# A change to a kernel

A Trainium2 kernel in raw Bass. Each change is traced through the code before it is run; then its result is given, and at the end why.

## The inputs

From the reference program:

~~~python
kernel_name = 'mk_sandwich_d1_jaxref_r8_a41854'
_drawn_inputs = setup_inputs
def setup_inputs(seed: int=0):
    np.random.seed(seed)
    _w = jnp.asarray
    def _L0_attn_setup():
        import jax, jax.numpy as jnp
        import numpy as np
        from jax import lax
        D_MODEL = 128
        STATE_DIM = 64
        BATCH = 4
        SEQ_LEN = 1024
        def _cayley_eigenvalues(a_params, n):
            half = n // 2
            a_full = jnp.zeros((n,), dtype=a_params.dtype)
            a_full = a_full.at[1:half + 1].set(a_params)
            a_full = a_full.at[half + 1:].set(-a_params[::-1][:n - half - 1])
            a_hat = jnp.fft.fft(a_full)
            omega = jnp.imag(a_hat)
            ones = jnp.ones_like(omega)
            num = lax.complex(ones, -omega)
            den = lax.complex(ones, omega)
            return num / den
        key = jax.random.key(seed)
        k1, k2, k3, k4 = jax.random.split(key, 4)
        u = jax.random.normal(k1, (BATCH, SEQ_LEN, D_MODEL), dtype=jnp.float32)
        a_params = jax.random.normal(k2, (STATE_DIM // 2,), dtype=jnp.float32) * 0.1
        B_w = jax.random.normal(k3, (STATE_DIM, D_MODEL), dtype=jnp.float32) / np.sqrt(D_MODEL)
        C_w = jax.random.normal(k4, (D_MODEL, STATE_DIM), dtype=jnp.float32) / np.sqrt(STATE_DIM)
        D = jnp.ones((D_MODEL,), dtype=jnp.float32)
        return {'u': u, 'a_params': a_params, 'B_w': B_w, 'C_w': C_w, 'D': D}
    _L0_attn_in = _L0_attn_setup()
    def _L0_ffn_setup():
        import jax, jax.numpy as jnp
        import numpy as np
        B, S, H = (2, 128, 128)
        E, F = (8, 512)
        GATE_TEMP = 0.1
        key = jax.random.key(seed)
        ks = jax.random.split(key, 6)
        s_h = 1.0 / np.sqrt(H)
        s_f = 1.0 / np.sqrt(F)
        return {'hidden_states': jax.random.normal(ks[0], (B, S, H), dtype=jnp.float32), 'w_router': jax.random.normal(ks[1], (H, E), dtype=jnp.float32) * s_h, 'w_gating': jax.random.normal(ks[2], (H, E), dtype=jnp.float32) * s_h, 'w_gate': jax.random.normal(ks[3], (E, H, F), dtype=jnp.float32) * s_h, 'w_up': jax.random.normal(ks[4], (E, H, F), dtype=jnp.float32) * s_h, 'w_down': jax.random.normal(ks[5], (E, F, H), dtype=jnp.float32) * s_f}
    _L0_ffn_in = _L0_ffn_setup()
    _d = {'L0_attn_u': _L0_attn_in['u'], 'L0_attn_a_params': _L0_attn_in['a_params'], 'L0_attn_B_w': _L0_attn_in['B_w'], 'L0_attn_C_w': _L0_attn_in['C_w'], 'L0_attn_D': _L0_attn_in['D'], 'L0_ffn_w_router': _L0_ffn_in['w_router'], 'L0_ffn_w_gating': _L0_ffn_in['w_gating'], 'L0_ffn_w_gate': _L0_ffn_in['w_gate'], 'L0_ffn_w_up': _L0_ffn_in['w_up'], 'L0_ffn_w_down': _L0_ffn_in['w_down']}
    _x0 = _d['L0_attn_u']
    _d['L0_attn_u'] = jax.random.normal(jax.random.fold_in(jax.random.key(seed), 1), (16, 512, 128), dtype=_x0.dtype)
    del _x0
    return _d
def setup_inputs(seed=0):
    import zlib
    import numpy as np
    out = dict(_drawn_inputs(seed))
    spreads = {'L0_attn_D': (1.0, 0.2)}
    factors = {}
    for name, (base, spread) in spreads.items():
        noise = np.random.default_rng([zlib.crc32(name.encode()), seed]).standard_normal(out[name].shape)
        drawn = base * np.exp(spread * noise) if base else spread * noise
        out[name] = jnp.asarray(drawn.astype(out[name].dtype))
    for name, factor in factors.items():
        out[name] = (out[name] * factor).astype(out[name].dtype)
    return out
~~~

## The kernel

This version passes the check below. Parts that the changes do not touch are left out, as marked.

~~~python
from contextlib import ExitStack
import numpy as np
import concourse.bass as bass
from concourse import mybir
P = 128
NCHUNK, SEQ, D = 16, 512, 128
NT = SEQ // P
NS = 64
E, F = 8, 512
NB = F // P
UNITS = E * NB
WCOLS = 3 * F
LAG = 3
RING = 4
GATE_SHARP = 10.0
AHEAD = 4
PIECES = WCOLS // F
X_AT = {"load_x": 0, "stats_x": 4, "norm_x": 5, "scale_x_a": 8, "scale_x_b": 9, "block_x": 10, "hi_x": 16, "du": 17,
        "lo_x": 17, "bu": 18, "enter": 19, "scan": 21, "leave": 22, "hi_w": 24, "lo_w": 25, "c": 27, "y": 28, "block_y": 30}
Y_AT = {"stats_y": 6, "norm_y": 7, "z_a": 10, "z_b": 11, "residual": 12, "stats_x1": 14, "norm_x1": 15, "scale_x1_a": 18,
        "scale_x1_b": 19, "block_xe": 20, "hi_xe": 25, "lo_xe": 26, "logits": 28, "softmax": 29, "peak": 30, "silus": 31}
FIRST_X_AT = {"scale_x_a": 0, "scale_x_b": 1, "turn_x": 3, "hi_x": 4, "du": 4, "lo_x": 4, "bu": 6, "enter": 7, "scan": 7,
              "leave": 9, "hi_w": 10, "lo_w": 10, "c": 12, "y": 13}
FIRST_Y_AT = {"turn_y": 14, "stats_y": 14, "norm_y": 15, "z_a": 17, "z_b": 18, "residual": 19, "stats_x1": 20, "norm_x1": 21,
              "scale_x1_a": 24, "scale_x1_b": 25, "turn_xe": 26, "hi_xe": 27, "lo_xe": 27, "logits": 28, "softmax": 29,
              "peak": 30, "silus": 31}
SECOND_X_AT = {"stats_x": 5, "norm_x": 6, "scale_x_a": 9, "scale_x_b": 10, "block_x": 12, "hi_x": 18, "du": 19, "lo_x": 19,
               "bu": 20, "enter": 21, "scan": 22, "leave": 23, "hi_w": 25, "lo_w": 26, "c": 28, "y": 29, "block_y": 30}
OWN_AT = {"exps": 0, "products": 1, "weights": 2}
FIRST_OWN_AT = {"softmax": 1, "peak": 2, "silus": 3, "exps": 4, "products": 5, "weights": 6, "weigh": 10}
FIN_AT = {"fin_turn": 7, "fin_stats": 12, "fin_norm": 13, "fin_a": 21, "fin_b": 22, "fin_add": 23}
def stages(b):
    if b == 0:
        return [(1, FIRST_X_AT), (1, FIRST_Y_AT), (2, SECOND_X_AT)]
    return [(c, at) for c, at in ((b + 1, Y_AT), (b + 2, X_AT)) if c < NCHUNK]
LN_EPS = 1e-5
MIX_EPS = 1e-9
HALF = SEQ // 2
WARM = (7, 3)
LATE_SPLITS = (3, 4, 6, 8, 10, 12, 14, 16, 17, 18, 20, 22)
SMALL = 32
PROJ = P + D + 2 * E
STORED = 16 * (D // SMALL)
X1S = 3
POOL_LO = (1, 3)
def on_pool(k):
    return k % 4 in POOL_LO
N_POOL_LO = sum(on_pool(k) for k in range(UNITS))
N_DVE_LO = UNITS - N_POOL_LO
def lo_count(k):
    return sum(on_pool(j) == on_pool(k) for j in range(k + 1))
def build(nc, x_in, proj_in, a_in, sines_in, d_in, wgate_in, wup_in, wdown_in, out):
    f32, f32r = mybir.dt.float32, mybir.dt.float32r
    ALU, ACT, AX = mybir.AluOpType, mybir.ActivationFunctionType, mybir.AxisListType
# ... lines 55 to 57 left out
    out_dram = nc.dram_tensor("out_scratch", [SEQ, D], f32, kind="Internal").ap()
    cw_dram = nc.dram_tensor("cw_scratch", [2, E, SEQ], f32, kind="Internal").ap()
    xn_dram = nc.dram_tensor("xn_scratch", [D, SEQ], f32, kind="Internal").ap()
    y_dram = nc.dram_tensor("y_scratch", [SEQ, D], f32, kind="Internal").ap()
    xe_dram = nc.dram_tensor("xe_scratch", [D, SEQ], f32, kind="Internal").ap()
    with ExitStack() as ctx:
        def sb(name, shape, dt=f32):
            return ctx.enter_context(nc.sbuf_tensor(name, shape, dt))
        def ps(name):
            return ctx.enter_context(nc.psum_tensor(name, [P, SEQ], f32))
        def sem(name):
            return ctx.enter_context(nc.semaphore(name))
# ... lines 70 to 81 left out
        cw_b = sb("cw_b", [P, 4, SEQ])
        y_part = sb("y_part", [P, 2, SEQ])
        acc = sb("acc", [P, 2, SEQ])
        act_hi, act_lo = sb("act_hi", [P, SEQ], f32r), sb("act_lo", [P, SEQ], f32r)
        x_sb, xn = sb("x_sb", [P, 2, NT, D]), sb("xn", [P, NT, D])
        y_sb = sb("y_sb", [P, SEQ])
        v_sb, sum_sb = sb("v_sb", [P, SEQ]), sb("sum_sb", [P, SEQ])
        x1 = sb("x1", [P, X1S, NT, D])
        o_sb = sb("o_sb", [P, NT, D])
        acc_t, ffn = sb("acc_t", [P, SEQ]), sb("ffn", [P, NT, D])
        trig = sb("trig", [P, SEQ])
        mix_t, feat, y_tok = sb("mix_t", [P, SEQ]), sb("feat", [P, SEQ]), sb("y_tok", [P, NT, D])
        proj_hi, proj_lo = sb("proj_hi", [P, P + D], f32r), sb("proj_lo", [P, P + D], f32r)
        router = sb("router", [P, 2, 2 * E], f32r)
        minus = sb("minus", [P, P], f32r)
        a_col, sines = sb("a_col", [NS // 2, 1]), sb("sines", [NS // 2, P])
        d_col = sb("d_col", [P, 1])
        ang = sb("ang", [P, 8])
        low = sb("low", [P, 2, SMALL + 1])
        high = sb("high", [P, 2, 4])
        stats, mv = sb("stats", [P, NT, 6]), sb("mv", [P, NT, 2])
        var_eps, rstd, shift = sb("var_eps", [P, NT]), sb("rstd", [P, NT]), sb("shift", [P, NT])
        lg, e_neg, e_pos = (sb(n, [P, NT, 2, E]) for n in ("lg", "e_neg", "e_pos"))
        gmax, gsum = sb("gmax", [P, NT, 2]), sb("gsum", [P, NT, 2])
        pr, psum_, den = sb("pr", [P, NT, E]), sb("psum_", [P, NT]), sb("den", [P, NT])
# ... lines 107 to 112 left out
        m_ps = ps("m_ps")
        n_ps = ps("n_ps")
        angle_loaded, small_loaded, out_free = sem("angle_loaded"), sem("small_loaded"), sem("out_free")
        x_loaded = [sem("x_loaded0"), sem("x_loaded1")]
        w_loaded = [sem("w_loaded0"), sem("w_loaded1")]
        w_hi_done, w_lo_done = sem("w_hi_done"), sem("w_lo_done")
        const_ready = sem("const_ready")
        proj_split, omega_ready, trig_link, trig_ready = sem("proj_split"), sem("omega_ready"), sem("trig_link"), sem("trig_ready")
        cw_stored, cw_spread = sem("cw_stored"), [sem(f"cw_spread{i}") for i in range(4)]
        mix_link, stat_ready, norm_link, fin_stat, fin_norm = sem("mix_link"), sem("stat_ready"), sem("norm_link"), sem("fin_stat"), sem("fin_norm")
        soft_link = sem("soft_link")
        var_ready, rstd_ready = sem("var_ready"), sem("rstd_ready")
        xn_ready, xn_turned = sem("xn_ready"), sem("xn_turned")
        act_hi_ready, act_lo_ready, du_ready = sem("act_hi_ready"), sem("act_lo_ready"), sem("du_ready")
        bu_ready, w_ready, mixed_ready, y_ready = sem("bu_ready"), sem("w_ready"), sem("mixed_ready"), sem("y_ready")
        y_turned, shift_ready, z_ready, x1_ready = sem("y_turned"), sem("shift_ready"), sem("z_ready"), sem("x1_ready")
        x1_shift_ready = sem("x1_shift_ready")
        xe_turned, xe_hi_ready, xe_lo_ready = sem("xe_turned"), sem("xe_hi_ready"), sem("xe_lo_ready")
        logits_ready, raw_read, lg_ready, silus_ready = sem("logits_ready"), sem("raw_read"), sem("lg_ready"), sem("silus_ready")
        cw_ready, cw_t_ready, gate_scaled = sem("cw_ready"), sem("cw_t_ready"), sem("gate_scaled")
        x_stat, x_link, x_rstd, x1n_ready = sem("x_stat"), sem("x_link"), sem("x_rstd"), sem("x1n_ready")
        x_blocked, x_stored, xt_loaded = sem("x_blocked"), sem("x_stored"), sem("xt_loaded")
        y_blocked, y_stored, y_loaded = sem("y_blocked"), sem("y_stored"), sem("y_loaded")
        xe_blocked, xe_stored, xet_loaded = sem("xe_blocked"), sem("xe_stored"), sem("xet_loaded")
        xn_tile, z_tile, x1_tile, fin_tile = sem("xn_tile"), sem("z_tile"), sem("x1_tile"), sem("fin_tile")
        w_half, x_copied = sem("w_half"), sem("x_copied")
# ... lines 139 to 148 left out
        SOFT_LINKS, ADDS = 8, E - 1
        def for_chunks(body):
            for c in range(NCHUNK):
                body(c, c % 2, c == 0, c == NCHUNK - 1)
# ... lines 153 to 155 left out
            def load_x(c):
                if c >= 2:
                    sp.wait_ge(x1_ready, c - 1)
                sp.dma_start(x_sb[:, c % 2], x_tok[c]).then_inc(x_loaded[c % 2], 16)
# ... lines 160 to 169 left out
            def store_cw(c, par):
                sp.wait_ge(cw_t_ready, c + 1)
                sp.dma_start(cw_dram[par], cw_t[0:E, :]).then_inc(cw_stored, 16)
            def spread_cw(c, par, e, first):
                if e == 0:
                    sp.wait_ge(cw_stored, 16 * (c + 1))
                if not (first and e < 4):
                    sp.wait_ge(part_ready, E * c + e - 3)
                row = cw_dram[par, e:e + 1, :].broadcast_to([P, SEQ])
                sp.dma_start(cw_b[:, e % 4, :], row).then_inc(cw_spread[e % 4], 16)
            def to_tokens(dram, src, done):
                blocks = dram.rearrange("(b c) (a r) -> a c b r", c=SMALL, r=SMALL)
                for a in range(D // SMALL):
                    sp.dma_start(blocks[a], src[a * SMALL:(a + 1) * SMALL, :].rearrange("c (b r) -> c b r", r=SMALL)
                                 ).then_inc(done, 16)
            def to_features(dram, src, done):
                blocks = dram.rearrange("(a r) (j b c) -> b r j a c", r=SMALL, j=NT, c=SMALL)
                for b in range(P // SMALL):
                    sp.dma_start(blocks[b], src[b * SMALL:(b + 1) * SMALL, :].rearrange("r (j a c) -> r j a c", j=NT, c=SMALL)
                                 ).then_inc(done, 16)
            def store_fin(c):
                sp.wait_ge(fin_turned, c + 1)
                if c > 0:
                    sp.wait_ge(fin_loaded, 16 * c)
                to_tokens(out_dram, acc_t, fin_stored)
            def load_fin(c):
                sp.wait_ge(fin_stored, STORED * (c + 1))
                if c > 0:
                    sp.wait_ge(fin_z, c)
                sp.dma_start(ffn[:], out_dram.rearrange("(j p) d -> p j d", p=P)).then_inc(fin_loaded, 16)
            def store_x_blocks(c):
                sp.wait_ge(x_blocked, c - 1)
                if c > 2:
                    sp.wait_ge(xt_loaded, 16 * (c - 2))
                to_features(xn_dram, mix_t, x_stored)
# ... lines 205 to 212 left out
            def store_y_blocks(c):
                sp.wait_ge(y_blocked, c - 1)
                if c > 2:
                    sp.wait_ge(y_loaded, 16 * (c - 2))
                to_tokens(y_dram, mix_t, y_stored)
            def load_y_tok(c):
                sp.wait_ge(y_stored, STORED * (c - 1))
                sp.wait_ge(z_ready, c)
                sp.dma_start(y_tok[:], y_dram.rearrange("(j p) d -> p j d", p=P)).then_inc(y_loaded, 16)
            def store_xe_blocks(c):
                sp.wait_ge(xe_blocked, c - 1)
                if c > 2:
                    sp.wait_ge(xet_loaded, 16 * (c - 2))
                to_features(xe_dram, acc_t, xe_stored)
            def load_xe_feat(c):
                sp.wait_ge(xe_stored, STORED * (c - 1))
                if c + 1 < NCHUNK:
                    sp.wait_ge(act_lo_ready, 2 * c + 1)
                    sp.wait_ge(du_ready, c + 2)
                sp.dma_start(feat[:], xe_dram).then_inc(xet_loaded, 16)
            def store_out(c):
                sp.wait_ge(fin_ready, c + 1)
                sp.dma_start(out_tok[c], o_sb[:]).then_inc(out_free, 16)
# ... lines 236 to 279 left out
        def _(pe):
            def exact(dst, w_h, w_l, x_h, x_l, start=True, stop=True):
                nc.tensor.matmul(dst, w_h, x_h, start=start, stop=False)
                nc.tensor.matmul(dst, w_h, x_l, start=False, stop=False)
                return nc.tensor.matmul(dst, w_l, x_h, start=False, stop=stop)
            def turn(dst, src):
                for j in range(NT):
                    last = nc.tensor.transpose(dst[:, j * P:(j + 1) * P], src(j), ident[:])
                return last
            def make_lo(n):
# ... lines 290 to 294 left out
                nc.tensor.matmul(dst[:], ident[:], stage[:, e % 2, cols], start=True, stop=False)
                nc.tensor.matmul(dst[:], minus[:], w_hi[:, e, cols], start=False, stop=True).then_inc(lo_made, 1)
            def early_turn_x():
                pe.wait_ge(xn_ready, 1)
                turn(n_ps, lambda j: xn[:, j, :]).then_inc(xn_turned, 1)
            def early_bu():
                pe.wait_ge(small_loaded, 32)
                pe.wait_ge(trig_link, 1)
                pe.wait_ge(x_copied, 1)
                nc.tensor.matmul(m_ps[:], proj[:, 0:P], hid[:, 0, :], start=True, stop=True).then_inc(bu_ready, 1)
            def early_c():
                pe.wait_ge(w_half, 1)
                nc.tensor.matmul(m_ps[:, 0:HALF], proj[:, P:P + D], v_sb[:, 0:HALF], start=True,
                                 stop=True).then_inc(half_mixed, 1)
                pe.wait_ge(w_ready, 1)
                nc.tensor.matmul(g_ps[1][:, 0:HALF], proj[:, P:P + D], v_sb[:, HALF:], start=True,
                                 stop=True).then_inc(mixed_ready, 1)
            def early_turn_y():
                pe.wait_ge(y_half, 1)
                nc.tensor.transpose(n_ps[:, 0:P], y_sb[:, 0:P], ident[:])
                nc.tensor.transpose(n_ps[:, P:2 * P], y_sb[:, P:2 * P], ident[:]).then_inc(y_half_turned, 1)
                pe.wait_ge(y_ready, 1)
                nc.tensor.transpose(u_ps[1][:, 0:P], y_sb[:, 2 * P:3 * P], ident[:])
                nc.tensor.transpose(u_ps[1][:, P:2 * P], y_sb[:, 3 * P:], ident[:]).then_inc(y_turned, 1)
            def early_turn_xe():
                pe.wait_ge(xn_tile, 1)
                nc.tensor.transpose(n_ps[:, 0:P], xn[:, 0, :], ident[:])
                pe.wait_ge(xn_tile, 2)
                nc.tensor.transpose(n_ps[:, P:2 * P], xn[:, 1, :], ident[:]).then_inc(xe_half_turned, 1)
                pe.wait_ge(x1n_ready, 1)
                nc.tensor.transpose(u_ps[1][:, 0:P], xn[:, 2, :], ident[:])
                nc.tensor.transpose(u_ps[1][:, P:2 * P], xn[:, 3, :], ident[:]).then_inc(xe_turned, 1)
            def keep_warm(n):
                for i in range(n):
                    last = nc.tensor.matmul(y_ps[1][:, 0:2 * P].rearrange("p (a b) -> p a b", a=2), ident[:],
                                            ident[:].unsqueeze(1).broadcast_to([P, 2, P]), start=True, stop=True)
                return last
            def mix_bu(c):
                pe.wait_ge(y_ready, c)
                pe.wait_ge(act_hi_ready, 2 * c - 1)
                pe.wait_ge(act_lo_ready, 2 * c - 1)
                exact(m_ps[:], proj_hi[:, 0:P], proj_lo[:, 0:P], act_hi[:], act_lo[:]).then_inc(bu_ready, 1)
            def mix_c(c):
                pe.wait_ge(act_hi_ready, 2 * c)
                pe.wait_ge(act_lo_ready, 2 * c)
                exact(m_ps[:], proj_hi[:, P:P + D], proj_lo[:, P:P + D], act_hi[:], act_lo[:]).then_inc(mixed_ready, 1)
            def first_turn_x():
                pe.wait_ge(xn_ready, 2)
                pe.wait_ge(raw_read, 1)
                turn(n_ps, lambda j: xn[:, j, :]).then_inc(xn_turned, 1)
            def first_turn_y():
                pe.wait_ge(y_ready, 2)
                turn(n_ps, lambda j: y_sb[:, j * P:(j + 1) * P]).then_inc(y_turned, 1)
            def first_turn_xe():
                pe.wait_ge(x1n_ready, 2)
                turn(n_ps, lambda j: xn[:, j, :]).then_inc(xe_turned, 1)
            def mix_logits(c):
                pe.wait_ge(xe_hi_ready, c + 1)
# ... lines 353 to 356 left out
                nc.tensor.matmul(n_ps[0:2 * E, :], router[:, 0, :], xe_lo[:, c % 2, :], start=False,
                                 stop=True).then_inc(logits_ready, 1)
            def turn_out_last(c, par):
                pe.wait_ge(raw_read, c + 1)
                pe.wait_ge(end_half, 1)
                nc.tensor.transpose(n_ps[:, 0:P], acc[:, par, 0:P], ident[:])
                nc.tensor.transpose(n_ps[:, P:2 * P], acc[:, par, P:2 * P], ident[:]).then_inc(end_half_turned, 1)
                pe.wait_ge(part_added, ADDS * (c + 1))
                nc.tensor.transpose(m_ps[:, 0:P], acc[:, par, 2 * P:3 * P], ident[:])
                nc.tensor.transpose(g_ps[0][:, 0:P], acc[:, par, 3 * P:], ident[:]).then_inc(fin_turned, 1)
            def gate_up(c, par, k, first):
                e, b, buf = k // NB, k % NB, k % 2
# ... lines 369 to 373 left out
                for dst, off, used, done in ((g_ps[buf], 0, gate_ready, g_done), (u_ps[buf], F, hid_ready, u_done)):
# ... lines 375 to 377 left out
                    exact(dst[:], w_hi[:, e, cols], w_lo[:, e, cols], xe_hi[:, par, :],
                          xe_lo[:, par, :]).then_inc(done, 1)
            def down(c, k, first, last_unit=False):
                e, b = k // NB, k % NB
                pe.wait_ge(hi_ready, UNITS * c + k + 1)
# ... lines 383 to 394 left out
            pe.wait_ge(angle_loaded, 32)
            nc.tensor.matmul(m_ps[:, 0:1], sines[:], a_col[:], start=True, stop=True).then_inc(omega_ready, 1)
            pe.wait_ge(const_ready, 4)
            keep_warm(WARM[0])
# ... lines 399 to 441 left out
        def _(act):
            def round_piece(e, i):
                if i == 0:
                    act.wait_ge(w_loaded[e % 2], 48 * (e // 2 + 1))
                cols = slice(i * F, (i + 1) * F)
                nc.scalar.activation(w_hi[:, e, cols], stage[:, e % 2, cols], ACT.Copy).then_inc(w_hi_done, 1)
            def keep_lo(n):
                e, cols = n // PIECES, slice(n % PIECES * F, (n % PIECES + 1) * F)
                act.wait_ge(lo_made, n + 1)
                nc.scalar.activation(w_lo[:, e, cols], (g_ps[0], u_ps[0], y_ps[0])[n % 3][:], ACT.Copy).then_inc(w_lo_act, 1)
            def early_norm_x():
                act.wait_ge(x_shift, 1)
                for j in range(NT):
                    last = nc.scalar.activation(xn[:, j, :], x_sb[:, 0, j, :], ACT.Identity, bias=shift[:, j:j + 1],
                                                scale=rstd[:, j:j + 1])
                last.then_inc(xn_ready, 1)
            def early_copy_x():
                act.wait_ge(xn_turned, 1)
                nc.scalar.activation(hid[:, 0, :], n_ps[:], ACT.Copy).then_inc(x_copied, 1)
            def early_z():
                act.wait_ge(shift_ready, 1)
                for j in range(NT):
                    src = n_ps[:, j * P:(j + 1) * P] if j < NT // 2 else u_ps[1][:, (j - NT // 2) * P:(j - NT // 2 + 1) * P]
                    nc.scalar.activation(x1[:, 0, j, :], src, ACT.Identity, bias=shift[:, j:j + 1],
                                         scale=rstd[:, j:j + 1]).then_inc(z_tile if j < NT - 1 else z_ready, 1)
            def early_hi_xe():
                act.wait_ge(xe_half_turned, 1)
                nc.scalar.activation(xe_hi[:, 0, 0:HALF], n_ps[:, 0:HALF], ACT.Copy).then_inc(xe_half_hi, 1)
                act.wait_ge(xe_turned, 1)
                nc.scalar.activation(xe_hi[:, 0, HALF:], u_ps[1][:, 0:HALF], ACT.Copy).then_inc(xe_hi_ready, 1)
            def early_du():
                nc.scalar.activation(y_sb[:], n_ps[:], ACT.Copy, scale=d_col[:]).then_inc(du_ready, 1)
            def mix_scale_x(c, tiles):
                if tiles[0] == 0:
# ... lines 476 to 487 left out
            def mix_hi_x(c):
                if c == 1:
                    act.wait_ge(xn_turned, 2)
                else:
                    act.wait_ge(xt_loaded, 16 * (c - 1))
                act.wait_ge(mixed_ready, c)
                src = n_ps if c == 1 else feat
                nc.scalar.activation(act_hi[:], src[:], ACT.Copy).then_inc(act_hi_ready, 1)
            def mix_du(c):
                if c <= 2:
                    act.wait_ge(y_turned, c)
                else:
                    act.wait_ge(y_blocked, c - 2)
                src = n_ps if c == 1 else feat
                nc.scalar.activation(y_sb[:], src[:], ACT.Copy, scale=d_col[:]).then_inc(du_ready, 1)
            def mix_hi_w(c):
                act.wait_ge(w_ready, c + 1)
                nc.scalar.activation(act_hi[:], v_sb[:], ACT.Copy).then_inc(act_hi_ready, 1)
            def mix_z(c, tiles):
                if tiles[0] == 0:
                    act.wait_ge(shift_ready, c + 1)
                    if c >= X1S:
                        act.wait_ge(fin_ready, c - X1S + 1)
                for j in tiles:
                    src = n_ps[:, j * P:(j + 1) * P] if c == 1 else y_tok[:, j, :]
                    last = nc.scalar.activation(x1[:, c % X1S, j, :], src, ACT.Identity,
                                                bias=shift[:, j:j + 1], scale=rstd[:, j:j + 1])
                if tiles[-1] == NT - 1:
                    last.then_inc(z_ready, 1)
            def mix_scale_x1(c, tiles):
# ... lines 518 to 526 left out
            def mix_hi_xe(c):
                if c == 1:
                    act.wait_ge(xe_turned, 2)
                else:
                    act.wait_ge(xet_loaded, 16 * (c - 1))
                src = n_ps if c == 1 else feat
                nc.scalar.activation(xe_hi[:, c % 2, :], src[:], ACT.Copy).then_inc(xe_hi_ready, 1)
            def mix_silus(c):
                act.wait_ge(lg_ready, c + 1)
                nc.scalar.activation(e_neg[:], lg[:], ACT.Silu, bias=-1.0)
                nc.scalar.activation(e_pos[:], lg[:], ACT.Silu, bias=1.0, scale=-1.0).then_inc(silus_ready, 1)
# ... lines 538 to 546 left out
            def silu(c, k, first):
                act.wait_ge(g_done, UNITS * c + k + 1)
                if not (first and k < 2):
                    act.wait_ge(hid_ready, UNITS * c + k - 1)
                nc.scalar.activation(gate[:, k % 2, :], g_ps[k % 2][:], ACT.Silu).then_inc(gate_ready, 1)
            def hid_high(c, k, first):
                act.wait_ge(hid_ready, UNITS * c + k + 1)
                if not (first and k < RING):
                    act.wait_ge(down_done, UNITS * c + k + 1 - RING)
                nc.scalar.activation(hid_hi[:, k % RING, :], hid[:, k % RING, :], ACT.Copy).then_inc(hi_ready, 1)
            act.wait_ge(const_ready, 4)
            nc.scalar.activation(ang[:, 6:7], ident[:, 0:1], ACT.Silu)
            nc.scalar.activation(minus[:], ident[:], ACT.Copy, scale=-1.0).then_inc(minus_ready, 1)
            act.wait_ge(small_loaded, 32)
            nc.scalar.activation(proj[:, P + D + E:], proj[:, P + D + E:], ACT.Copy, scale=GATE_SHARP).then_inc(gate_scaled, 1)
            nc.scalar.activation(proj_hi[:], proj[:, 0:P + D], ACT.Copy)
            act.wait_ge(gate_scaled, 1)
            nc.scalar.activation(router[:, 0, :], proj[:, P + D:], ACT.Copy).then_inc(proj_split, 1)
            early_norm_x()
            round_piece(0, 0)
# ... lines 567 to 588 left out
            def body(c, par, first, last):
                for k in range(UNITS):
# ... lines 591 to 600 left out
                    for m, at in stages(c):
                        if k == at.get("z_a"):
                            mix_z(m, (0, 1))
                        if k == at.get("z_b"):
                            mix_z(m, (2, 3))
                        if k == at.get("scale_x_a"):
                            mix_scale_x(m, (0, 1))
                        if k == at.get("scale_x_b"):
                            mix_scale_x(m, (2, 3))
                        if k == at.get("hi_x"):
                            mix_hi_x(m)
                        if k == at.get("du"):
                            mix_du(m)
                        if k == at.get("hi_w"):
                            mix_hi_w(m)
                        if k == at.get("scale_x1_a"):
                            mix_scale_x1(m, (0, 1))
                        if k == at.get("scale_x1_b"):
                            mix_scale_x1(m, (2, 3))
                        if k == at.get("hi_xe"):
                            mix_hi_xe(m)
                        if k == at.get("silus"):
                            mix_silus(m)
                    if not first:
                        if k == FIN_AT["fin_a"]:
                            fin_scale(c - 1, (0, 1))
# ... lines 627 to 637 left out
        def _(dve):
            def measure(src, st, link):
                for j in range(NT):
                    last = nc.vector.bn_stats(st[:, j, :], src(j))
                last.then_inc(link, 1)
            def mean_var_1(st, m, ve, link, at):
                dve.wait_ge(link, at + 1)
                nc.vector.tensor_tensor(m[:], st[:, :, 1:3], st[:, :, 4:6], ALU.add)
                nc.vector.tensor_tensor(ve[:], st[:, :, 1], st[:, :, 4], ALU.subtract).then_inc(link, 1)
            def mean_var_2(m, ve, link, at):
                dve.wait_ge(link, at + 2)
                nc.vector.tensor_tensor(m[:], m[:], pair_mean[:], ALU.mult)
                nc.vector.scalar_tensor_tensor(out=ve[:], in0=ve[:], scalar=0.25, in1=ve[:], op0=ALU.mult,
                                               op1=ALU.mult).then_inc(link, 1)
            def mean_var_3(m, ve, link, at):
                dve.wait_ge(link, at + 3)
                return nc.vector.scalar_tensor_tensor(out=ve[:], in0=m[:, :, 1], scalar=LN_EPS, in1=ve[:],
                                                      op0=ALU.add, op1=ALU.add)
            def mean_var(st, m, ve, link, at):
                mean_var_1(st, m, ve, link, at)
                mean_var_2(m, ve, link, at)
                return mean_var_3(m, ve, link, at)
            def shifts(dst, m, r):
                return nc.vector.scalar_tensor_tensor(out=dst[:], in0=m[:, :, 0], scalar=-1.0, in1=r[:],
                                                      op0=ALU.mult, op1=ALU.mult)
            def mix_stats_x(c):
                dve.wait_ge(x_loaded[c % 2], 16 * (c // 2 + 1))
                if c == 0:
                    measure(lambda j: x_sb[:, 0, j, :], stats, mix_link)
                else:
                    measure(lambda j: x_sb[:, c % 2, j, :], stats3, x_stat)
            def early_var(n):
                mean_var(stats, mv, var_eps, mix_link, (0, 5, 8)[n - 1]).then_inc(var_ready, 1)
            def scan_link(c, n):
                return 3 + n if c == 0 else 11 + 2 * (c - 1) + n
            def early_shift_x():
                dve.wait_ge(rstd_ready, 1)
                shifts(shift, mv, rstd).then_inc(x_shift, 1)
            def block_x(c):
# ... lines 677 to 681 left out
                nc.vector.transpose(mix_t[:], xn[:].rearrange("p j d -> p (j d)")).then_inc(x_blocked, 1)
            def block_y(c):
                dve.wait_ge(y_ready, c + 1)
                dve.wait_ge(x_stored, STORED * (c - 1))
                nc.vector.transpose(mix_t[:], y_sb[:]).then_inc(y_blocked, 1)
            def block_xe(c):
                dve.wait_ge(x1n_ready, c + 1)
                dve.wait_ge(fin_stored, STORED * (c - 1))
                if c > 2:
                    dve.wait_ge(xe_stored, STORED * (c - 2))
                nc.vector.transpose(acc_t[:], xn[:].rearrange("p j d -> p (j d)")).then_inc(xe_blocked, 1)
            def mix_lo_x(c):
                dve.wait_ge(act_hi_ready, 2 * c - 1)
                if c == 1:
                    dve.wait_ge(du_ready, 2)
                src = n_ps if c == 1 else feat
                nc.vector.tensor_tensor(act_lo[:], src[:], act_hi[:].bitcast(f32), ALU.subtract).then_inc(act_lo_ready, 1)
            def mix_enter(c):
                dve.wait_ge(bu_ready, c + 1)
                if c == 1:
                    dve.wait_ge(cw_t_ready, 1)
                nc.vector.tensor_tensor(v_sb[:], m_ps[:], trig[:], ALU.mult).then_inc(mix_link, 1)
            def mix_scan(c):
                dve.wait_ge(mix_link, scan_link(c, 1))
                nc.vector.tensor_tensor_scan(sum_sb[:], v_sb[:], v_sb[:], 0.0, ALU.add, ALU.bypass).then_inc(mix_link, 1)
            def mix_leave(c):
                dve.wait_ge(mix_link, scan_link(c, 2))
                nc.vector.tensor_tensor(v_sb[:], sum_sb[:], trig[:], ALU.mult).then_inc(w_ready, 1)
            def mix_lo_w(c):
                dve.wait_ge(w_ready, c + 1)
                dve.wait_ge(act_hi_ready, 2 * c)
                nc.vector.tensor_tensor(act_lo[:], v_sb[:], act_hi[:].bitcast(f32), ALU.subtract).then_inc(act_lo_ready, 1)
            def mix_y(c):
                dve.wait_ge(mixed_ready, c + 1)
                nc.vector.tensor_tensor(y_sb[:], m_ps[:], y_sb[:], ALU.add).then_inc(y_ready, 1)
            def mix_stats_y(c):
                if c == 1:
                    dve.wait_ge(y_turned, 2)
                    measure(lambda j: n_ps[:, j * P:(j + 1) * P], stats, stat_ready)
                else:
                    dve.wait_ge(y_loaded, 16 * (c - 1))
                    measure(lambda j: y_tok[:, j, :], stats, stat_ready)
            def early_shift_y():
                dve.wait_ge(rstd_ready, 2)
                shifts(shift, mv, rstd).then_inc(shift_ready, 1)
            def mix_stats_x1(c):
                dve.wait_ge(x1_ready, c + 1)
                measure(lambda j: x1[:, c % X1S, j, :], stats, stat_ready)
            def early_shift_x1():
                dve.wait_ge(rstd_ready, 3)
                shifts(shift, mv, rstd).then_inc(x1_shift_ready, 1)
            def mix_lo_xe(c):
                dve.wait_ge(xe_hi_ready, c + 1)
                src = n_ps if c == 1 else feat
                nc.vector.tensor_tensor(xe_lo[:, c % 2, :], src[:], xe_hi[:, c % 2, :].bitcast(f32),
                                        ALU.subtract).then_inc(xe_lo_ready, 1)
            def groups(t):
                return t[:].rearrange("p j r e -> p (j r) e")
            def wide(t, n):
                return t.unsqueeze(2).broadcast_to([P, t.shape[1], n])
            def mix_softmax_in(c):
                dve.wait_ge(logits_ready, c + 1)
                for q in range(P // SMALL):
                    last = nc.vector.transpose(sum_sb[q * SMALL:(q + 1) * SMALL, 0:P], n_ps[0:SMALL, q * P:(q + 1) * P])
                last.then_inc(raw_read, 1)
                dve.wait_ge(raw_read, c + 1)
                parts = sum_sb[:, 0:P].rearrange("p (j h q) -> p j h q", h=2, q=2 * E)
                nc.vector.tensor_tensor(lg[:].rearrange("p j r e -> p j (r e)"), parts[:, :, 0, :], parts[:, :, 1, :],
                                        ALU.add).then_inc(soft_link, 1)
            def mix_peak(c):
                at, pair = SOFT_LINKS * c, "p j r -> p (j r)"
# ... lines 753 to 756 left out
                nc.vector.tensor_tensor(groups(lg), groups(lg), wide(gmax[:].rearrange(pair), E),
                                        ALU.subtract).then_inc(lg_ready, 1)
            def mix_exps(c):
                at = SOFT_LINKS * c + 2
# ... lines 761 to 797 left out
            def fin_stats(c):
                dve.wait_ge(fin_loaded, 16 * (c + 1))
                measure(lambda j: ffn[:, j, :], stats2, fin_stat)
# ... lines 801 to 807 left out
            def fin_mean_var_last():
                mean_var(stats2, mv2, var_eps2, fin_link, 0).then_inc(fin_var, 1)
            def fin_shifts_last():
                dve.wait_ge(fin_rstd, NCHUNK)
                shifts(shift2, mv2, rstd2).then_inc(fin_shift, 1)
# ... lines 813 to 822 left out
            def hid_low(c, k, first, last_unit=False):
                if on_pool(k) and not last_unit:
                    return
                dve.wait_ge(hi_ready, UNITS * c + k + 1)
                nc.vector.tensor_tensor(hid_lo[:, k % RING, :], hid[:, k % RING, :], hid_hi[:, k % RING, :].bitcast(f32),
                                        ALU.subtract).then_inc(lo_dve, 1)
# ... lines 829 to 836 left out
            def then(ins, *meanwhile):
                links[0] += 1
                ins.then_inc(trig_link, 1)
                for step in meanwhile:
                    step()
                dve.wait_ge(trig_link, links[0])
# ... lines 843 to 915 left out
            dve.wait_ge(mix_link, 5)
            nc.vector.tensor_tensor(v_sb[:, 0:HALF], sum_sb[:, 0:HALF], trig[:, 0:HALF], ALU.mult).then_inc(w_half, 1)
            nc.vector.tensor_tensor(v_sb[:, HALF:], sum_sb[:, HALF:], trig[:, HALF:], ALU.mult).then_inc(w_ready, 1)
            dve.wait_ge(du_ready, 1)
            dve.wait_ge(half_mixed, 1)
            nc.vector.tensor_tensor(y_sb[:, 0:HALF], m_ps[:, 0:HALF], y_sb[:, 0:HALF], ALU.add).then_inc(y_half, 1)
            dve.wait_ge(mixed_ready, 1)
            nc.vector.tensor_tensor(y_sb[:, HALF:], g_ps[1][:, 0:HALF], y_sb[:, HALF:], ALU.add).then_inc(y_ready, 1)
            dve.wait_ge(y_half_turned, 1)
            nc.vector.bn_stats(stats[:, 0, :], n_ps[:, 0:P])
# ... lines 926 to 932 left out
            for j in range(NT + 1):
                if j < NT:
# ... lines 935 to 938 left out
                    nc.vector.tensor_tensor(x1[:, 0, j, :], x_sb[:, 0, j, :], x1[:, 0, j, :],
                                            ALU.add).then_inc(x1_tile if j < NT - 1 else x1_ready, 1)
                if j > 0:
                    if j < NT:
# ... lines 943 to 952 left out
            dve.wait_ge(xe_half_hi, 1)
            nc.vector.tensor_tensor(xe_lo[:, 0, 0:HALF], n_ps[:, 0:HALF], xe_hi[:, 0, 0:HALF].bitcast(f32), ALU.subtract)
            dve.wait_ge(xe_hi_ready, 1)
            nc.vector.tensor_tensor(xe_lo[:, 0, HALF:], u_ps[1][:, 0:HALF], xe_hi[:, 0, HALF:].bitcast(f32),
                                    ALU.subtract).then_inc(xe_lo_ready, 1)
            def body(c, par, first, last):
                for k in range(UNITS):
                    hidden(c, k, first)
                    if k >= 1:
                        hid_low(c, k - 1, first)
                    elif not first:
                        hid_low(c - 1, UNITS - 1, False)
                    own = FIRST_OWN_AT if first else OWN_AT
                    if k == own.get("softmax"):
                        mix_softmax_in(0)
                    if k == own.get("peak"):
                        mix_peak(0)
                    if k == own["exps"]:
                        mix_exps(c)
                    if k == own["products"]:
                        mix_products(c)
                    if k == own["weights"]:
                        mix_weights(c)
                    if first and k == FIRST_OWN_AT["weigh"]:
                        weigh(0, 0, 0, True)
# ... lines 978 to 981 left out
                    for m, at in stages(c):
# ... lines 983 to 990 left out
                        if k == at.get("block_xe"):
                            block_xe(m)
                        if k == at.get("lo_xe"):
                            mix_lo_xe(m)
                        if k == at.get("lo_x"):
                            mix_lo_x(m)
                        if k == at.get("enter"):
                            mix_enter(m)
                        if k == at.get("scan"):
                            mix_scan(m)
                        if k == at.get("leave"):
                            mix_leave(m)
                        if k == at.get("lo_w"):
                            mix_lo_w(m)
                        if k == at.get("softmax"):
                            mix_softmax_in(m)
                        if k == at.get("peak"):
                            mix_peak(m)
                        if k == at.get("y"):
                            mix_y(m)
                        if k == at.get("block_y"):
                            block_y(m)
                    if not first:
                        if k == FIN_AT["fin_turn"]:
                            fin_turn(c - 1, 1 - par)
# ... lines 1016 to 1030 left out
            nc.vector.tensor_tensor(acc[:, end, 0:HALF], acc[:, end, 0:HALF], y_part[:, (E - 1) % 2, 0:HALF],
                                    ALU.add).then_inc(end_half, 1)
            dve.wait_ge(part_ready, E * NCHUNK)
            nc.vector.tensor_tensor(acc[:, end, HALF:], acc[:, end, HALF:], y_part[:, (E - 1) % 2, HALF:],
                                    ALU.add).then_inc(part_added, 1)
            fin_stats_last()
            fin_mean_var_last()
            fin_shifts_last()
            dve.wait_ge(out_free, 16 * NCHUNK)
            nc.vector.tensor_scalar(o_sb[:, NT - 1, :], g_ps[0][:, 0:P], mv2[:, NT - 1, 0:1], rstd2[:, NT - 1:NT],
                                    ALU.subtract, ALU.mult).then_inc(end_link, 1)
            for j in range(NT - 1):
                dve.wait_ge(fin_tile, j + 1)
# ... lines 1044 to 1051 left out
        def _(pool):
            def split_piece(e, i):
                pool.wait_ge(w_hi_done, PIECES * e + i + 1)
                cols = slice(i * F, (i + 1) * F)
                nc.gpsimd.tensor_tensor(w_lo[:, e, cols], stage[:, e % 2, cols], w_hi[:, e, cols].bitcast(f32),
                                        ALU.subtract).then_inc(w_lo_done, 1)
            def early_rstd(n):
                pool.wait_ge(var_ready, n)
                nc.gpsimd.tensor_tensor(rstd[:], var_eps[:], half[:], ALU.pow).then_inc(rstd_ready, 1)
            def moments(st, m, ve, link, at):
                nc.gpsimd.tensor_tensor(m[:], st[:, :, 1:3], st[:, :, 4:6], ALU.add)
                nc.gpsimd.tensor_tensor(ve[:], st[:, :, 1], st[:, :, 4], ALU.subtract).then_inc(link, 1)
                pool.wait_ge(link, at + 1)
                nc.gpsimd.tensor_tensor(m[:], m[:], minus_mean[:], ALU.mult)
                nc.gpsimd.tensor_tensor(ve[:], ve[:], ve[:], ALU.mult).then_inc(link, 1)
                pool.wait_ge(link, at + 2)
                nc.gpsimd.tensor_scalar(ve[:], ve[:], 0.25, LN_EPS, ALU.mult, ALU.add).then_inc(link, 1)
                pool.wait_ge(link, at + 3)
                nc.gpsimd.tensor_tensor(ve[:], ve[:], m[:, :, 1], ALU.add).then_inc(link, 1)
                pool.wait_ge(link, at + 4)
            def mix_norm_x(c):
                pool.wait_ge(x_stat, c)
                moments(stats3, mv3, var_eps3, x_link, 4 * (c - 1))
                nc.gpsimd.tensor_tensor(rstd3[:], var_eps3[:], half[:], ALU.pow).then_inc(x_rstd, 1)
                pool.wait_ge(x_rstd, c)
                nc.gpsimd.tensor_tensor(shift3[:], mv3[:, :, 0], rstd3[:], ALU.mult).then_inc(x_shift, 1)
            def mix_norm(c, n):
                pool.wait_ge(stat_ready, 2 * (c - 1) + n)
                moments(stats, mv, var_eps, norm_link, 8 * (c - 1) + 4 * (n - 1))
                nc.gpsimd.tensor_tensor(rstd[:], var_eps[:], half[:], ALU.pow).then_inc(rstd_ready, 1)
                pool.wait_ge(rstd_ready, 2 * c + n + 1)
                nc.gpsimd.tensor_tensor(shift[:], mv[:, :, 0], rstd[:],
                                        ALU.mult).then_inc(shift_ready if n == 1 else x1_shift_ready, 1)
            def mix_residual(c):
                pool.wait_ge(z_ready, c + 1)
                nc.gpsimd.tensor_tensor(x1[:, c % X1S], x_sb[:, c % 2], x1[:, c % X1S], ALU.add).then_inc(x1_ready, 1)
            def fin_norms(c):
                pool.wait_ge(fin_stat, c + 1)
                moments(stats2, mv2, var_eps2, fin_norm, 4 * c)
                nc.gpsimd.tensor_tensor(rstd2[:], var_eps2[:], half[:], ALU.pow).then_inc(fin_rstd, 1)
                pool.wait_ge(fin_rstd, c + 1)
                nc.gpsimd.tensor_tensor(shift2[:], mv2[:, :, 0], rstd2[:], ALU.mult).then_inc(fin_shift, 1)
            def fin_rsqrt_last():
                pool.wait_ge(fin_var, 1)
                nc.gpsimd.tensor_tensor(rstd2[:], var_eps2[:], half[:], ALU.pow).then_inc(fin_rstd, 1)
            def fin_residual(c, par):
                pool.wait_ge(fin_z, c + 1)
                nc.gpsimd.tensor_tensor(o_sb[:], x1[:, c % X1S], o_sb[:], ALU.add).then_inc(fin_ready, 1)
            def hid_low(c, k, first):
                if not on_pool(k):
                    return
                pool.wait_ge(hi_ready, UNITS * c + k + 1)
                nc.gpsimd.tensor_tensor(hid_lo[:, k % RING, :], hid[:, k % RING, :], hid_hi[:, k % RING, :].bitcast(f32),
                                        ALU.subtract).then_inc(lo_pool, 1)
            def add_part(c, par, e):
                pool.wait_ge(part_ready, E * c + e + 1)
                if e > 1:
                    pool.wait_ge(part_added, ADDS * c + e - 1)
                nc.gpsimd.tensor_tensor(acc[:, par, :], acc[:, par, :], y_part[:, e % 2, :], ALU.add).then_inc(part_added, 1)
            nc.gpsimd.memset(ident[:], 0.0).then_inc(const_ready, 1)
            pool.wait_ge(const_ready, 2)
            nc.gpsimd.affine_select(out=ident[:], in_=ident[:], compare_op=ALU.not_equal, fill=1.0, base=0,
                                    pattern=[[-1, P]], channel_multiplier=1).then_inc(const_ready, 2)
            early_rstd(1)
            pool.wait_ge(w_ready, 1)
            pool.wait_ge(proj_split, 1)
            nc.gpsimd.tensor_tensor(router[:, 1, :], proj[:, P + D:], router[:, 0, :].bitcast(f32), ALU.subtract)
            nc.gpsimd.tensor_tensor(proj_lo[:], proj[:, 0:P + D], proj_hi[:].bitcast(f32),
                                    ALU.subtract).then_inc(proj_split, 1)
            early_rstd(2)
            early_rstd(3)
            mix_norm_x(1)
            def body(c, par, first, last):
                for k in range(UNITS):
                    if k >= 1:
                        hid_low(c, k - 1, first)
                    elif not first:
                        hid_low(c - 1, UNITS - 1, False)
                    if k % NB == 0 and k >= 12:
                        add_part(c, par, k // NB - 2)
                    if k in (0, 4) and not first:
# ... lines 1133 to 1162 left out
def kernel(L0_attn_u, L0_attn_a_params, L0_attn_B_w, L0_attn_C_w, L0_attn_D, L0_ffn_w_router, L0_ffn_w_gating,
# ... lines 1164 to 1179 left out
    args = [nc.dram_tensor(n, a.shape, mybir.dt.from_np(a.dtype), kind="ExternalInput").ap() for n, a in arrays.items()]
    args.append(nc.dram_tensor("x_out", (NCHUNK, SEQ, D), mybir.dt.float32, kind="ExternalOutput").ap())
# ... lines 1182 to 1184 left out
~~~

## The check

Each version is built for the chip and then run in the instruction-level simulator with its race detector on. The run must end, and the outputs must be finite and agree with the reference within bounds. A version can fail by a data race, a semaphore race, a deadlock, NaN or inf, wrong values, a read of memory that it has not written, or a refusal by the build. The simulator fills memory that was never written with NaN and refuses most reads of bytes that still belong to an earlier tile. The race detector takes semaphore waits and drains, with what follows from them, as order. Queue order serves between TensorE's matmuls and transposes, except in the row-tile case below; on another engine it does not order a compute instruction's write after an earlier compute instruction's read, whatever the distance. It also counts as data races, when nothing orders them, two engines on one PSUM bank and 32-partition quadrant, reads included; two matmuls from different row tiles of one tiling mode into one bank and quadrant; and two Pool instructions in which different Q7 cores both read or both write the same 16 partitions, the cores being counted from each operand's start partition. A wait on an engine's compute instruction covers its earlier compute instructions. Most reads of SBUF or PSUM bytes last written under another tensor's name are refused, padding included.

## Change 1, to the kernel above

~~~diff
--- before.py
+++ after.py
@@ -16,16 +16,16 @@
 AHEAD = 4
 PIECES = WCOLS // F
 X_AT = {"load_x": 0, "stats_x": 4, "norm_x": 5, "scale_x_a": 8, "scale_x_b": 9, "block_x": 10, "hi_x": 16, "du": 17,
-        "lo_x": 17, "bu": 18, "enter": 19, "scan": 21, "leave": 22, "hi_w": 24, "lo_w": 25, "c": 27, "y": 28, "block_y": 30}
+        "lo_x": 17, "bu": 18, "enter": 19, "scan": 21, "leave": 22, "move_sines": 23, "fold": 23, "hi_w": 24, "lo_w": 25, "c": 27, "y": 28, "block_y": 30}
 Y_AT = {"stats_y": 6, "norm_y": 7, "z_a": 10, "z_b": 11, "residual": 12, "stats_x1": 14, "norm_x1": 15, "scale_x1_a": 18,
         "scale_x1_b": 19, "block_xe": 20, "hi_xe": 25, "lo_xe": 26, "logits": 28, "softmax": 29, "peak": 30, "silus": 31}
 FIRST_X_AT = {"scale_x_a": 0, "scale_x_b": 1, "turn_x": 3, "hi_x": 4, "du": 4, "lo_x": 4, "bu": 6, "enter": 7, "scan": 7,
-              "leave": 9, "hi_w": 10, "lo_w": 10, "c": 12, "y": 13}
+              "leave": 8, "move_sines": 9, "fold": 9, "hi_w": 10, "lo_w": 10, "c": 12, "y": 13}
 FIRST_Y_AT = {"turn_y": 14, "stats_y": 14, "norm_y": 15, "z_a": 17, "z_b": 18, "residual": 19, "stats_x1": 20, "norm_x1": 21,
               "scale_x1_a": 24, "scale_x1_b": 25, "turn_xe": 26, "hi_xe": 27, "lo_xe": 27, "logits": 28, "softmax": 29,
               "peak": 30, "silus": 31}
 SECOND_X_AT = {"stats_x": 5, "norm_x": 6, "scale_x_a": 9, "scale_x_b": 10, "block_x": 12, "hi_x": 18, "du": 19, "lo_x": 19,
-               "bu": 20, "enter": 21, "scan": 22, "leave": 23, "hi_w": 25, "lo_w": 26, "c": 28, "y": 29, "block_y": 30}
+               "bu": 20, "enter": 21, "scan": 22, "leave": 23, "move_sines": 24, "fold": 24, "hi_w": 25, "lo_w": 26, "c": 28, "y": 29, "block_y": 30}
 OWN_AT = {"exps": 0, "products": 1, "weights": 2}
 FIRST_OWN_AT = {"softmax": 1, "peak": 2, "silus": 3, "exps": 4, "products": 5, "weights": 6, "weigh": 10}
 FIN_AT = {"fin_turn": 7, "fin_stats": 12, "fin_norm": 13, "fin_a": 21, "fin_b": 22, "fin_add": 23}
@@ -91,6 +91,7 @@
         acc_t, ffn = sb("acc_t", [P, SEQ]), sb("ffn", [P, NT, D])
         trig = sb("trig", [P, SEQ])
         mix_t, feat, y_tok = sb("mix_t", [P, SEQ]), sb("feat", [P, SEQ]), sb("y_tok", [P, NT, D])
+        w_sin = sb("w_sin", [NS, SEQ])
         proj_hi, proj_lo = sb("proj_hi", [P, P + D], f32r), sb("proj_lo", [P, P + D], f32r)
         router = sb("router", [P, 2, 2 * E], f32r)
         minus = sb("minus", [P, P], f32r)
@@ -123,6 +124,7 @@
         soft_link = sem("soft_link")
         var_ready, rstd_ready = sem("var_ready"), sem("rstd_ready")
         xn_ready, xn_turned = sem("xn_ready"), sem("xn_turned")
+        parts_ready, sines_moved, lo_link = sem("parts_ready"), sem("sines_moved"), sem("lo_link")
         act_hi_ready, act_lo_ready, du_ready = sem("act_hi_ready"), sem("act_lo_ready"), sem("du_ready")
         bu_ready, w_ready, mixed_ready, y_ready = sem("bu_ready"), sem("w_ready"), sem("mixed_ready"), sem("y_ready")
         y_turned, shift_ready, z_ready, x1_ready = sem("y_turned"), sem("shift_ready"), sem("z_ready"), sem("x1_ready")
@@ -337,7 +339,9 @@
             def mix_c(c):
                 pe.wait_ge(act_hi_ready, 2 * c)
                 pe.wait_ge(act_lo_ready, 2 * c)
-                exact(m_ps[:], proj_hi[:, P:P + D], proj_lo[:, P:P + D], act_hi[:], act_lo[:]).then_inc(mixed_ready, 1)
+                nc.tensor.matmul(m_ps[:], proj_hi[:, P:P + D], act_hi[:], start=True, stop=False)
+                nc.tensor.matmul(m_ps[:], proj_lo[:, P:P + D], act_hi[:], start=False,
+                                 stop=True).then_inc(mixed_ready, 1)
             def first_turn_x():
                 pe.wait_ge(xn_ready, 2)
                 pe.wait_ge(raw_read, 1)
@@ -500,9 +504,12 @@
                     act.wait_ge(y_blocked, c - 2)
                 src = n_ps if c == 1 else feat
                 nc.scalar.activation(y_sb[:], src[:], ACT.Copy, scale=d_col[:]).then_inc(du_ready, 1)
+            def mix_move_sines(c):
+                act.wait_ge(parts_ready, c)
+                nc.scalar.activation(w_sin[:], m_ps[NS:P, :], ACT.Copy).then_inc(sines_moved, 1)
             def mix_hi_w(c):
                 act.wait_ge(w_ready, c + 1)
-                nc.scalar.activation(act_hi[:], v_sb[:], ACT.Copy).then_inc(act_hi_ready, 1)
+                nc.scalar.activation(act_hi[0:NS, :], v_sb[0:NS, :], ACT.Copy).then_inc(act_hi_ready, 1)
             def mix_z(c, tiles):
                 if tiles[0] == 0:
                     act.wait_ge(shift_ready, c + 1)
@@ -611,6 +618,8 @@
                             mix_hi_x(m)
                         if k == at.get("du"):
                             mix_du(m)
+                        if k == at.get("move_sines"):
+                            mix_move_sines(m)
                         if k == at.get("hi_w"):
                             mix_hi_w(m)
                         if k == at.get("scale_x1_a"):
@@ -706,11 +715,15 @@
                 nc.vector.tensor_tensor_scan(sum_sb[:], v_sb[:], v_sb[:], 0.0, ALU.add, ALU.bypass).then_inc(mix_link, 1)
             def mix_leave(c):
                 dve.wait_ge(mix_link, scan_link(c, 2))
-                nc.vector.tensor_tensor(v_sb[:], sum_sb[:], trig[:], ALU.mult).then_inc(w_ready, 1)
+                nc.vector.tensor_tensor(m_ps[:], sum_sb[:], trig[:], ALU.mult).then_inc(parts_ready, 1)
+            def mix_fold(c):
+                dve.wait_ge(sines_moved, c)
+                nc.vector.tensor_tensor(v_sb[0:NS, :], m_ps[0:NS, :], w_sin[:], ALU.add).then_inc(w_ready, 1)
             def mix_lo_w(c):
                 dve.wait_ge(w_ready, c + 1)
                 dve.wait_ge(act_hi_ready, 2 * c)
-                nc.vector.tensor_tensor(act_lo[:], v_sb[:], act_hi[:].bitcast(f32), ALU.subtract).then_inc(act_lo_ready, 1)
+                nc.vector.tensor_tensor(act_hi[NS:P, :], v_sb[0:NS, :], act_hi[0:NS, :].bitcast(f32),
+                                        ALU.subtract).then_inc(act_lo_ready, 1)
             def mix_y(c):
                 dve.wait_ge(mixed_ready, c + 1)
                 nc.vector.tensor_tensor(y_sb[:], m_ps[:], y_sb[:], ALU.add).then_inc(y_ready, 1)
@@ -1000,6 +1013,8 @@
                             mix_scan(m)
                         if k == at.get("leave"):
                             mix_leave(m)
+                        if k == at.get("fold"):
+                            mix_fold(m)
                         if k == at.get("lo_w"):
                             mix_lo_w(m)
                         if k == at.get("softmax"):
@@ -1117,7 +1132,9 @@
             pool.wait_ge(proj_split, 1)
             nc.gpsimd.tensor_tensor(router[:, 1, :], proj[:, P + D:], router[:, 0, :].bitcast(f32), ALU.subtract)
             nc.gpsimd.tensor_tensor(proj_lo[:], proj[:, 0:P + D], proj_hi[:].bitcast(f32),
-                                    ALU.subtract).then_inc(proj_split, 1)
+                                    ALU.subtract).then_inc(lo_link, 1)
+            pool.wait_ge(lo_link, 1)
+            nc.gpsimd.memset(proj_lo[NS:P, P:P + D].bitcast(f32), 0.0).then_inc(proj_split, 1)
             early_rstd(2)
             early_rstd(3)
             mix_norm_x(1)
~~~

### Trace

1. Hunks in order.
- X_AT, FIRST_X_AT, SECOND_X_AT: add `move_sines` and `fold` at units 23, 9, 24; FIRST `leave` moves from 9 to 8.
- New SBUF tensor `w_sin` [64, 512] fp32; new semaphores `parts_ready`, `sines_moved`, `lo_link`.
- `mix_c` (PE): three matmuls become two, both on `act_hi`, into `m_ps`.
- `mix_move_sines` (ACT): reads `m_ps[64:128]`, writes `w_sin`. `mix_hi_w` writes only `act_hi[0:64]`.
- ACT body calls `mix_move_sines`.
- `mix_leave` (DVE) writes `m_ps`, increments `parts_ready`. `mix_fold` reads `m_ps[0:64]` and `w_sin`, writes `v_sb[0:64]`, increments `w_ready`. `mix_lo_w` writes `act_hi[64:128]`.
- DVE body calls `mix_fold`.
- Pool preamble: a memset of `proj_lo[64:128, P:P+D]` through `.bitcast(f32)`, after `lo_link`; it now carries `proj_split`.

2. Counts. The X stages run for m = 1 (FIRST), 2 (SECOND), 3 to 15 (X_AT), once each. Chunk 0 uses the unchanged preamble lines, which leave `w_ready` at 1 and do not touch `parts_ready` or `sines_moved`. For m = 1: leave brings `parts_ready` to 1, `act.wait_ge(parts_ready, c)` needs 1; the copy brings `sines_moved` to 1, the fold needs 1; the fold brings `w_ready` to 2, and `wait_ge(w_ready, c + 1)` needs 2. For m = 8: 8, 8, 9. For m = 15: 15, 15, 16. Each semaphore has one incrementing engine per value. `act_hi_ready` and `act_lo_ready` still reach 2c at `hi_w` and `lo_w`. `proj_split` still gets two increments. The counts agree.

3. Can the new waits form a cycle? For m = 1 DVE issues leave at k = 8, ACT waits on it at k = 9, DVE waits on ACT at k = 9 in the fold. Inside unit 9, ACT's earlier instructions need from DVE `hid_ready` counts of `hidden`, which DVE issues first in each unit, before the fold. DVE's `hid_low(c, 8)` needs `hi_ready` for unit 8; its place in ACT's `body` is left out. Leave at 8 needs only the scan at 7. The same shape holds at 22/23 and 23/24. The printed lines show no cycle.

4. `m_ps` accesses per chunk: `mix_bu` writes, `mix_enter` reads, leave writes, ACT reads the upper half, the fold reads the lower half, `mix_c` writes, `mix_y` reads.
- Leave after enter's read, same engine: `mix_scan` waits `scan_link(c, 1)` from enter, leave waits `scan_link(c, 2)` from the scan. Ordered by semaphores.
- ACT read after leave: `parts_ready`. Fold after ACT: `sines_moved`, so the two engines are never on the bank together, and leave's write is covered through the same chain.
- `mix_c` after both reads: `act_lo_ready >= 2c` comes from `mix_lo_w`, which waited `w_ready >= c + 1` from the fold.
- `start=True` on the first matmul overwrites the DVE-written data over all 128 partitions and 512 columns.
- For c = 1, `dve.wait_ge(cw_t_ready, 1)` in enter precedes leave. Other users of `m_ps` in left-out lines are not guessed at.

5. `w_sin`: first written by ACT for m = 1, whole [64, 512], before the fold's read. Is the next ACT write ordered after the fold's read? `parts_ready >= c + 1` comes from a later DVE instruction, and a wait on it covers the earlier fold. Closed.

6. `v_sb[0:64]` fold write after the scan's read: scan, `mix_link`, leave, `parts_ready`, ACT, `sines_moved`, fold. Next chunk's enter writes `v_sb` after `bu_ready`, behind `y_ready`, behind `mixed_ready`, behind both readers. No gap there.

7. `act_hi[64:128]` DVE write against `mix_bu`'s read of `act_hi`: enter waited `bu_ready`, and the chain reaches `mix_lo_w` through `w_ready`. Against `mix_lo_x`'s read: covered by that same wait. The next `mix_hi_x` waits `mixed_ready >= c`, after `mix_c`'s reads. `act_lo` is now written only in `mix_lo_x`, whose wait on `act_hi_ready` follows that same `mixed_ready`.

8. Values. The old product was C_dup · [cos part; sin part] over 128 rows. The new one is `proj_hi`(rows 0:64)·hi + `proj_hi`(rows 64:128)·lo + `proj_lo`(rows 0:64)·hi, with `proj_lo` rows 64:128 zero. This equals C·(cos part + sin part) only if rows 64:128 of `proj[:, P:P+D]` repeat rows 0:64 with the same sign. The packing is in `kernel` and `trig` is built in the DVE preamble, both left out. Enter and leave use the same `trig`, and cos·cos + sin·sin has equal signs, which fits a plain repeat. The printed lines give no fault.

9. Operand legality on ACT and DVE. Leave writes fp32 to PSUM from two SBUF inputs starting at partition 0. The fold has one PSUM input, as the Trainium skill's PSUM page requires. `mix_lo_w` has both SBUF inputs at partition 0 and the output at 64; the back end's check compares inputs. ACT copies partitions 64:128 to 0:64. On a 64-partition shift between input and output the Trainium skill does not say; starts of 0 and 64 are quadrant-aligned. This stays a build risk.

10. Pool preamble. The memset overwrites bytes that the previous Pool instruction wrote; `pool.wait_ge(lo_link, 1)` orders them, including the change of cores for partitions 64:128. The next Pool instruction, `early_rstd(2)`, writes `rstd` over partitions 0 to 127, counted from start 0: cores 4 to 7 write partitions 64:128. The memset starts at partition 64, so by the check's counting cores 0 to 3 write partitions 64:128. Different cores both write the same 16 partitions. Is there an order between the two?

11. After the memset comes `pool.wait_ge(var_ready, 2)`. It orders the memset only if DVE's second `early_var` follows a wait on `proj_split >= 2`. For chunk 0 `early_bu` and `early_c` use raw `proj`, and `early_var(2)` follows `y_half_turned` and `y_turned`, PE work needing only `w_half`, `w_ready`, `y_half`, `y_ready`. No printed wait on `proj_split >= 2` lies on that path; `proj_lo` and `router[:, 1]` are first needed at the logits and `mix_bu(1)`, which come after `rstd_ready` 2 and 3. Pool itself has no wait on `proj_split` at 2. The Trainium skill's GPSIMD page states that consecutive Pool instructions are no barrier between cores. The PE preamble lines are left out. If the rule counts the same partitions regardless of tensor, as its wording reads, the memset and `rstd` write are an unordered pair. If it needs overlapping bytes, they do not overlap.

12. The memset writes an f32r tensor through an fp32 view, and `mix_c` feeds it to an f32r matmul. All other printed producers of f32r operands write at f32r. Whether the build refuses this, the Trainium skill does not say; a zero is representable, but a producer-type check would come before any run.

13. Weighing. All semaphore counts and the `m_ps`, `w_sin`, `v_sb`, `act_hi` chains close. Open are the Pool core pair of steps 10 and 11, which follows from the check's stated wording and printed lines, and the build risks of steps 9 and 12, which rest on no stated rule. The forecast is a data race in the Pool preamble, between the partition-64 memset and `early_rstd(2)`, with a build refusal second.

Verdict before the run: it fails with a data race (chance of passing: 30 in 100).

### Result

The version failed with a data race.

~~~text
RaceCondition: Serialization hazard (Pool instruction with Q7 core 0 writing SBUF partitions 64-79 then Pool instruction with Q7 core 4 writing SBUF partitions 64-79): the earlier instruction is Pool instruction #11 and engine Pool is only synchronized with Pool instructions through #10 when the current instruction issues; two Q7 cores both reading, or both writing, the same 16 SBUF partitions at the same time can corrupt data and hang the Pool engine (seen on trn2 hardware). Make the Pool engine wait for the earlier instruction's completion before it issues the current one.
Earlier instruction:
I-16422 :  PL Memset wait:S[lo_link]>=1 out=[dt.float32@proj_lo_set+16512:[[256, 64], [1, 128]]] mode=Const constant=0  update:S[proj_split]++1
Current instruction:
I-16424 :  PL TensorTensor wait:S[var_ready]>=2 out=[dt.float32@rstd_set:[[4, 128], [1, 4]]] in=[dt.float32@var_eps_set:[[4, 128], [1, 4]], dt.float32@half_set:[[4, 128], [1, 4]]] op=AluOpType.pow  update:S[rstd_ready]++1
~~~

## Trying a fix

Steps 10 and 11 found it: Pool instruction #11, the memset on `lo_link`, has core 0 on partitions 64-79, where core 4 writes `rstd` after only `var_ready` 2. Pool must await the memset itself; it already raises `proj_split` to 2.

~~~diff
--- before.py
+++ after.py
@@ -1136,4 +1136,5 @@
             pool.wait_ge(lo_link, 1)
             nc.gpsimd.memset(proj_lo[NS:P, P:P + D].bitcast(f32), 0.0).then_inc(proj_split, 1)
+            pool.wait_ge(proj_split, 2)
             early_rstd(2)
             early_rstd(3)
~~~

`proj_split` gets one increment from ScalarE, already awaited by Pool, and one from the memset, so 2 means the memset has completed before `early_rstd(2)` issues. No count changes, and the wait needs nothing later, so no cycle arises. The build has passed. What remains is whether the packed rows of `proj` repeat with equal sign, and left-out users of `m_ps`; both likely hold. Chance of passing: 82 in 100.

The patched version passed the check.

The pass confirms that the wait on `proj_split` at 2 orders the memset before `early_rstd(2)` and that no second fault showed; the patched version was not run on a chip. It cures the fault and keeps the whole change. It gives up only the overlap of the memset with the `rstd` write. A memset of the same columns over all 128 partitions would not do, since rows 0 to 63 of `proj_lo` are needed.

## Why change 1 failed

The deciding rule comes from the check's description and from the message: cores are counted from each operand's start partition, and the pair is judged by shared partitions, not by shared bytes or tensors. `lo_link` orders only the pair before the memset. In the passing kernel the Pool instruction before `early_rstd(2)` was the `proj_lo[:]` subtract, which starts at partition 0, so each core kept its own partitions in both.

The message says such pairs can corrupt data and hang the Pool engine, as seen on trn2 hardware.

The trace in hindsight. Steps 10 and 11 decided it, by the count of cores from partition 64 and the search for a wait. The message settles step 11's doubt: the rule needs shared partitions, not overlapping bytes, and the left-out PE lines give no order. The build accepted the partition shifts of step 9 and the fp32 view of step 12; the patched version keeps both, with the memset still on Pool. Steps 3, 4, 8 and 11 rested partly on left-out lines; step 8's repeat of rows was a guess that the simulator pass agrees with.

To carry over. When a Pool instruction is added whose operand starts at another partition than those of the Pool instructions around it, count the cores of each from its operand's start. Where different cores both read, or both write, the same 16 partitions, whatever the tensors, Pool must have waited for the earlier instruction to complete before it issues the later one. This holds for any two Pool instructions with no such order between them, not only for direct neighbours. A wait placed before the new instruction leaves the one after it open.
